# A change to a kernel

A Trainium2 kernel in raw Bass. Each change is traced through the code before it is run; then its result is given, and at the end why.

## The inputs

From the reference program:

~~~python
kernel_name = 'mk_adaln_d1_jaxref_r4_f38356'
_drawn_inputs = setup_inputs
def setup_inputs(seed: int=0):
    np.random.seed(seed)
    _w = jnp.asarray
    def _L0_attn_setup():
        import jax, jax.numpy as jnp
        import numpy as np
        HEADS = 16
        DIM_HEAD = 64
        SCALE = DIM_HEAD ** (-0.5)
        key = jax.random.key(seed)
        k1, k2, k3 = jax.random.split(key, 3)
        B, N, D = (4, 1024, 256)
        inner = HEADS * DIM_HEAD
        x = jax.random.normal(k1, (B, N, D), dtype=jnp.float32)
        w_qkv = jax.random.normal(k2, (D, 3 * inner), dtype=jnp.float32) * D ** (-0.5)
        w_out = jax.random.normal(k3, (inner, D), dtype=jnp.float32) * inner ** (-0.5)
        b_out = jnp.zeros((D,), dtype=jnp.float32)
        return {'x': x, 'w_qkv': w_qkv, 'w_out': w_out, 'b_out': b_out}
    _L0_attn_in = _L0_attn_setup()
    def _L0_ffn_setup():
        import jax, jax.numpy as jnp
        import numpy as np
        B, S, F, E, K = (4, 256, 256, 8, 2)
        H = 4 * F
        key = jax.random.key(seed)
        ks = jax.random.split(key, 7)
        def xavier(k, shape):
            fan_in, fan_out = (shape[-2], shape[-1])
            scale = jnp.sqrt(6.0 / (fan_in + fan_out))
            return jax.random.uniform(k, shape, jnp.float32, -scale, scale)
        return {'x': jax.random.normal(ks[0], (B, S, F), jnp.float32), 'Wg': xavier(ks[1], (F, E)), 'bg': jnp.zeros((E,), jnp.float32), 'W1': xavier(ks[2], (E, F, H)), 'b1': jnp.zeros((E, H), jnp.float32), 'W2': xavier(ks[3], (E, H, F)), 'b2': jnp.zeros((E, F), jnp.float32)}
    _L0_ffn_in = _L0_ffn_setup()
    _L0_c = _w((lambda *s: np.random.randn(*s).astype(np.float32) * 0.05)(1, 256))
    _L0_wmod = _w((lambda *s: np.random.randn(*s).astype(np.float32) * 0.05)(256, 6 * 256) * 256 ** (-0.5))
    _d = {'L0_attn_x': _L0_attn_in['x'], 'L0_attn_w_qkv': _L0_attn_in['w_qkv'], 'L0_attn_w_out': _L0_attn_in['w_out'], 'L0_attn_b_out': _L0_attn_in['b_out'], 'L0_ffn_Wg': _L0_ffn_in['Wg'], 'L0_ffn_bg': _L0_ffn_in['bg'], 'L0_ffn_W1': _L0_ffn_in['W1'], 'L0_ffn_b1': _L0_ffn_in['b1'], 'L0_ffn_W2': _L0_ffn_in['W2'], 'L0_ffn_b2': _L0_ffn_in['b2'], 'L0_c': _L0_c, 'L0_wmod': _L0_wmod}
    _x0 = _d['L0_attn_x']
    _d['L0_attn_x'] = jax.random.normal(jax.random.fold_in(jax.random.key(seed), 1), (1, 4096, 256), dtype=_x0.dtype)
    del _x0
    return _d
def setup_inputs(seed=0):
    import zlib
    import numpy as np
    out = dict(_drawn_inputs(seed))
    spreads = {'L0_attn_b_out': (0.0, 0.32),
     'L0_ffn_bg': (0.0, 0.504),
     'L0_ffn_b1': (0.0, 0.512),
     'L0_ffn_b2': (0.0, 0.417)}
    factors = {}
    for name, (base, spread) in spreads.items():
        noise = np.random.default_rng([zlib.crc32(name.encode()), seed]).standard_normal(out[name].shape)
        drawn = base * np.exp(spread * noise) if base else spread * noise
        out[name] = jnp.asarray(drawn.astype(out[name].dtype))
    for name, factor in factors.items():
        out[name] = (out[name] * factor).astype(out[name].dtype)
    return out
~~~

## The kernel

This version passes the check below. Parts that the changes do not touch are left out, as marked.

~~~python
from contextlib import ExitStack
import concourse.bass as bass
from concourse import mybir
F32 = mybir.dt.float32
F32R = mybir.dt.float32r
BF16 = mybir.dt.bfloat16
I32 = mybir.dt.int32
ALU = mybir.AluOpType
ACT = mybir.ActivationFunctionType
AX = mybir.AxisListType.X
P = 128
N = 4096
D = 256
C = D // P
HD = 1024
J = HD // P
DH = 64
TILES = N // P
ST = 4
SBN = TILES // ST
STOK = ST * P
# ... lines 22 to 24 left out
GT = 8
# ... lines 26 to 29 left out
ROW = D + E + 1
MAXB = N // BT
EPS = 1e-5
SCALE = DH ** -0.5
BIG = 3.0e38
def bc(ap, axis, shape):
    return ap.unsqueeze(axis).to_broadcast(shape)
class Link:
    def __init__(self, eng, sem):
        self.eng, self.sem, self.base, self.n = eng, sem, 0, 0
    def link(self, ins):
        self.n += 1
        ins.then_inc(self.sem, 1)
        self.eng.wait_ge(self.sem, self.base + self.n)
    def link_apart(self, ins, turn):
        self.link(ins)
        self.eng.sem_inc(turn, 1)
# ... lines 47 to 56 left out
def adaln_block(nc, x, w_qkv, w_out, b_out, Wg, bg, W1, b1, W2, b2, cvec, wmod, out):
    ctx = ExitStack()
    with ctx:
        def sb(name, shape, dt, stack=ctx):
            return stack.enter_context(nc.sbuf_tensor(name, shape, dt))
        def sem(name):
            return ctx.enter_context(nc.semaphore(name))
        ps = ctx.enter_context(nc.psum_tensor("ps", [P, 8, 512], F32))
        ident = sb("ident", [P, P], F32)
        before_bf = sb("before_bf", [P, P], BF16)
        ones_bf = sb("ones_bf", [P, P], BF16)
        lane = sb("lane", [P, E], F32)
# ... lines 69 to 74 stand in the diff
        modc = sb("modc", [P, 4, C], F32)
        shift_b = sb("shift_b", [P, C, P], F32)
        gates = sb("gates", [P, 2, D], F32)
        gate_s = sb("gate_s", [P, 2, D], F32)
        gate_m = sb("gate_m", [P, 2, D], F32)
        bo_bc = sb("bo_bc", [P, D], F32)
# ... lines 81 to 87 left out
        counts = sb("counts", [P, E], I32)
        blocks = sb("blocks", [P, E], I32)
        pad_id = sb("pad_id", [P, BI], I32)
        y_w = sb("y_w", [P, BI, E], F32)
        y_id = sb("y_id", [P, BI], I32)
# ... lines 93 to 95 left out
        wv_raw = sb("wv_raw", [P, C, HD], F32)
        wvT = sb("wvT", [P, J, D], F32)
        wout_sb = sb("wout_sb", [P, J, D], F32)
        a_stack = ExitStack()
        wqk_hi = sb("wqk_hi", [P, C, 2 * HD], F32R, a_stack)
        wqk_lo = sb("wqk_lo", [P, C, 2 * HD], F32R, a_stack)
        x_in = sb("x_in", [P, ST, D], F32, a_stack)
        xn = sb("xn", [P, ST, D], F32, a_stack)
# ... lines 104 to 113 stand in the diff
        k_hi = sb("k_hi", [P, 2, ST, P], F32R, a_stack)
        k_lo = sb("k_lo", [P, 2, ST, P], F32R, a_stack)
        q_exp = sb("q_exp", [P, 2, HD], F32, a_stack)
        q_max = sb("q_max", [P, 2, 2 * J], F32, a_stack)
        q_sum = sb("q_sum", [P, 2, 2 * J], F32, a_stack)
        q_rec = sb("q_rec", [P, 2, 2 * J], F32, a_stack)
        ctx_t = sb("ctx_t", [P, P], F32, a_stack)
        k_blk = sb("k_blk", [P, J], F32, a_stack)
        k_nmax = sb("k_nmax", [P, J], F32, a_stack)
        k_dm = sb("k_dm", [P, J], F32, a_stack)
        k_alpha = sb("k_alpha", [P, J], F32, a_stack)
        k_part = sb("k_part", [P, J], F32, a_stack)
        setup_stack = ExitStack()
        wqk_raw = sb("wqk_raw", [P, C, 2 * HD], F32, setup_stack)
# ... lines 128 to 141 left out
        bb_stack = ExitStack()
        ctx_n = sb("ctx_n", [P, J, P], F32, bb_stack)
        cw = sb("cw", [P, J, D], F32, bb_stack)
        fold = sb("fold", [P, C, D], F32, bb_stack)
        fold_hi = sb("fold_hi", [P, C, D], F32R, bb_stack)
        fold_lo = sb("fold_lo", [P, C, D], F32R, bb_stack)
# ... lines 148 to 157 stand in the diff
        rows = sb("rows", [P, 2, GT, ROW], F32, bb_stack)
        probs = sb("probs", [P, GT, E], F32, bb_stack)
        cand = sb("cand", [P, GT, E], F32, bb_stack)
        rest = sb("rest", [P, GT, E], F32, bb_stack)
        pick = sb("pick", [P, 2, GT, E], F32, bb_stack)
        chosen = sb("chosen", [P, GT, E], F32, bb_stack)
        chosen_bf = sb("chosen_bf", [P, GT + 1, E], BF16, bb_stack)
        red = sb("red", [P, GT], F32, bb_stack)
        spot = sb("spot", [P, GT, E], F32, bb_stack)
        spot_k = sb("spot_k", [P, 2, GT], F32, bb_stack)
        spot_i = sb("spot_i", [P, 2, GT, 2], I32, bb_stack)
        bb_stack.close()
# ... lines 170 to 184 left out
        h_store = nc.dram_tensor("h_store", [SBN, 2, P, C, STOK], F32).ap()
        s_c = sem("s_c")
        s_wmod = sem("s_wmod")
        s_wqk = sem("s_wqk")
        s_small = sem("s_small")
        s_fold_in = sem("s_fold_in")
# ... lines 191 to 197 stand in the diff
        s_modr = sem("s_modr")
        s_bgp = sem("s_bgp")
        s_bgr = sem("s_bgr")
        s_whqk = sem("s_whqk")
        s_wlqk = sem("s_wlqk")
# ... lines 203 to 210 stand in the diff
        s_hlo = sem("s_hlo")
        s_hk = sem("s_hk")
        s_hst = sem("s_hst")
        s_kt = sem("s_kt")
# ... lines 215 to 219 left out
        s_klo = sem("s_klo")
        s_ctx = sem("s_ctx")
        s_acc = sem("s_acc")
# ... lines 223 to 236 left out
        s_at = sem("s_at")
        s_x1 = sem("s_x1")
        s_x1out = [sem(f"s_x1out{i}") for i in range(2)]
        s_row = sem("s_row")
# ... lines 241 to 243 left out
        s_lgs = sem("s_lgs")
# ... lines 245 to 247 left out
        s_spot = sem("s_spot")
# ... lines 249 to 266 left out
        s_y = sem("s_y")
# ... lines 268 to 270 left out
        s_turn_dve = sem("s_turn_dve")
# ... lines 272 to 275 left out
        TWO = 2
        FOUR = 4
# ... lines 278 to 281 left out
        CREDIT = 16
        KT, TR, CX = 4, 6, 7
        AT, RT, LG, RK = 0, 2, 4, 6
# ... lines 285 to 287 left out
        def three(pairs):
            ops = [(a, b) for (ah, al), (bh, bl) in pairs for a, b in ((ah, bh), (ah, bl), (al, bh))]
            return [(a, b, i == 0, i == len(ops) - 1) for i, (a, b) in enumerate(ops)]
# ... lines 291 to 295 left out
        def experts(eng, reg, body):
            def one(e, par, last):
# ... lines 298 to 312 left out
        def _(sp):
            def wait_reg(s, value):
                sp.wait_ge(s, value)
                sp.sem_inc(s_turn, 1)
            for s in s_x1out:
                sp.sem_inc(s, CREDIT)
            sp.dma_start(c_rows[:, :], cvec.rearrange("a (c p) -> (a c) p", p=P)).then_inc(s_c, 16)
            sp.dma_start(b1_rows[:, :], b1.rearrange("e (m p) -> (e m) p", p=P)).then_inc(s_c, 16)
            sp.dma_start(x_in[:, :, :], x_t[:, 0:ST, :]).then_inc(s_x, 16)
            sp.dma_start(wmod_sb[:, :, :], wmod.rearrange("(c p) n -> p c n", p=P)).then_inc(s_wmod, 16)
            sp.dma_start(wqk_raw[:, :, :], w_qkv[:, 0:2 * HD].rearrange("(c p) n -> p c n", p=P)).then_inc(s_wqk, 16)
            sp.dma_start(bo_bc[:, :], b_out.partition_broadcast(P)).then_inc(s_small, 16)
            sp.dma_start(bg_bc[:, :], bg.partition_broadcast(P)).then_inc(s_small, 16)
            sp.dma_start(wg_raw[:, :, :], Wg.rearrange("(c p) e -> p c e", p=P)).then_inc(s_small, 16)
            sp.dma_start(wv_raw[:, :, :], w_qkv[:, 2 * HD:3 * HD].rearrange("(c p) n -> p c n", p=P)).then_inc(s_fold_in, 16)
            sp.dma_start(wout_sb[:, :, :], w_out.rearrange("(j p) n -> p j n", p=P)).then_inc(s_fold_in, 16)
            def spread(s, load_next, reuse):
                if load_next:
                    wait_reg(s_xn, s + 1)
                    sp.dma_start(x_in[:, :, :], x_t[:, bass.ds((s + 1) * ST, ST), :]).then_inc(s_x, 16)
                if reuse:
                    wait_reg(s_kt, (s - 1) * J)
                wait_reg(s_hlo, (s + 1) * C)
                par = s & 1
                sp.dma_start(h_k[:, bass.ds(par, 1), :, :, :].rearrange("p a b c t -> p (a b c t)").bitcast(F32),
                             h_q[:, :, :, :].rearrange("p b c t -> p (b c t)").bitcast(F32)).then_inc(s_hk, 16)
                sp.dma_start(h_store[bass.ds(s, 1), :, :, :, :].rearrange("a b p c t -> p (a b) (c t)"),
                             h_q[:, :, :, :].rearrange("p b c t -> p b (c t)").bitcast(F32)).then_inc(s_hst, 16)
# ... lines 341 to 345 left out
            sp.wait_ge(s_ctx, SBN * J + TWO)
            sp.wait_ge(s_acc, SBN * J + TWO)
            sp.wait_ge(s_qlo, TILES)
            sp.wait_ge(s_al, SBN * J)
            sp.wait_ge(s_hk, 16 * SBN)
            sp.wait_ge(s_hst, 16 * SBN)
            def load_group(g):
                par = g % 2
                if g >= 2:
                    sp.wait_ge(s_row, (g - 1) * GT)
                    sp.wait_ge(s_at, (g - 1) * GT)
                for part in range(2):
                    for u in range(2):
                        sp.dma_start(h_b[:, par, part, u, :, :].rearrange("p c t -> p (c t)").bitcast(F32),
                                     h_store[2 * g + u, part, :, :, :].rearrange("p c t -> p (c t)")).then_inc(s_hb[par], 16)
                sp.dma_start(x_b[:, par, :, :], x_t[:, g * GT:(g + 1) * GT, :]).then_inc(s_xb[par], 16)
# ... lines 362 to 365 left out
            load_group(1)
            sp.wait_ge(s_pad, 2)
            for g in range(GROUPS):
# ... lines 369 to 375 stand in the diff
            with sp.Fori(0, E) as e:
                n = sp.value_load(counts[0:1, bass.ds(e, 1)], min_val=0, max_val=N)
                sp.dma_start(lists[bass.ds(e * CAP + n, BT), :].rearrange("(p i) c -> p i c", i=BI), pad[:, :, :]).then_inc(s_padw, 16)
# ... lines 379 to 388 left out
            def expert(e, par, nb, last):
# ... lines 390 to 393 left out
                with sp.Fori(0, nb) as b:
# ... lines 395 to 398 left out
            for half in range(2):
                sp.wait_ge(s_x1out[half], 16 * GROUPS + CREDIT)
        @block.gpsimd
        def _(pool):
            for s in s_free:
                pool.sem_inc(s, 1)
            pool.memset(ident[:, :], 0.0).then_inc(s_pool, 1)
            pool.memset(before_bf[:, :], 1.0).then_inc(s_pool, 1)
            pool.wait_ge(s_pool, 2)
            pool.affine_select(out=ident[:, :], in_=ident[:, :], compare_op=ALU.not_equal, fill=1.0,
                               base=0, pattern=[[-1, P]], channel_multiplier=1).then_inc(s_const, 1)
# ... lines 410 to 415 stand in the diff
                      allow_small_or_imprecise_dtypes=True).then_inc(s_const, 1)
            pool.iota(list_next[:, :], pattern=[[CAP, E]], base=0, channel_multiplier=0,
                      allow_small_or_imprecise_dtypes=True).then_inc(s_const, 1)
# ... lines 419 to 428 stand in the diff
                    pool.wait_ge(s_qhi, s * ST + (i + 1))
# ... lines 430 to 435 stand in the diff
                    pool.sem_inc(s_turn_pool, 1)
                    for i in range(GT):
                        for k in range(2):
                            pool.indirect_dma_start(lists[:, :], bass.IndirectOffsetOnAxis(ap=spot_i[:, par, i, k:k + 1], axis=0),
                                                    rows[:, par, i, :], None).then_inc(s_list[par], 16)
                    if par == 1:
                        for q in range(2):
                            pool.wait_ge(s_list[q], gg * LISTED + LISTED)
                            pool.sem_inc(s_free[q], 1)
            for half in range(2):
                pool.wait_ge(s_x1out[half], 16 * GROUPS + CREDIT)
# ... lines 447 to 450 left out
            def expert(e, par, nb, last):
                if not last:
                    pool.wait_ge(s_whi, e * 2 + 3)
                    pool.tensor_tensor(w1_lo[1 - par][:, :, :], w1_raw[:, :, :], w1_hi[1 - par][:, :, :].bitcast(F32), ALU.subtract).then_inc(s_pool, 1)
                    pool.wait_ge(s_whi, e * 2 + 4)
                    pool.tensor_tensor(w2_lo[1 - par][:, :, :], w2_raw[:, :, :], w2_hi[1 - par][:, :, :].bitcast(F32), ALU.subtract).then_inc(s_wlo, 1)
                with pool.Fori(0, nb) as b:
                    gv = now(pool, g)
                    for i in range(BI):
                        pool.wait_ge(s_y, gv * 2 + (i + 1 + TWO))
                        pool.wait_ge(s_added, gv * 32 + (16 * i + DMA2))
                        pool.sem_inc(s_turn_pool, 1)
                        pool.indirect_dma_start(out[:, :], bass.IndirectOffsetOnAxis(ap=y_id[:, i:i + 1], axis=0),
                                                y[:, i, :], None, compute_op=ALU.add).then_inc(s_added, 16)
# ... lines 465 to 467 left out
            pool.sem_inc(s_done, 1)
        @block.scalar
        def _(act):
# ... lines 471 to 481 stand in the diff
                    act.wait_ge(s_q, s * ST)
# ... lines 483 to 488 stand in the diff
                act.activation(q_exp[:, i % 2, :], q_exp[:, i % 2, :], ACT.Exp, scale=SCALE).then_inc(s_qe, 1)
            def q_hi(s, i):
# ... lines 491 to 503 stand in the diff
            q_hi(0, 0)
            q_e(0, 2)
            q_hi(0, 1)
# ... lines 507 to 510 left out
            def body(s, more, more2):
                def k_e(j):
                    act.wait_ge(s_nm, s * J + (j + 1))
                    act.wait_ge(s_kT, s * J + (j - 1 + TWO))
                    act.activation(k_exp[:, j % 2, :], ps[:, KT + j % 2, :], ACT.Exp, bias=k_nmax[:, j:j + 1],
                                   accum_out=k_part[:, j:j + 1]).then_inc(s_ke, 1)
                    act.activation(k_alpha[:, j:j + 1], k_dm[:, j:j + 1], ACT.Exp).then_inc(s_al, 1)
                def k_h(j):
                    act.wait_ge(s_kT, s * J + (j + 1 + TWO))
# ... lines 520 to 528 stand in the diff
                        if j == 2:
                            act.wait_ge(s_ctx, s * J + TWO)
                        for slot, step, i in ((1, q_e, 0), (2, q_e, 1), (3, q_hi, 0), (4, q_e, 2),
# ... lines 532 to 539 stand in the diff
            superblocks(act, body)
            for b in range(4):
                act.wait_ge(s_cw, b + 1)
# ... lines 543 to 554 stand in the diff
                    act.wait_ge(s_lgs, gg * 2 + (par + 1 + TWO))
                    act.activation(probs[:, :, :], probs[:, :, :], ACT.Exp).then_inc(s_pe, 1)
            act.wait_ge(s_counts, 1)
            g = block_counter(act, "g_act")
            def block_hi(n):
                act.wait_ge(s_bt, n + 1 + ONE)
                for c in range(C):
                    last = act.activation(xT_hi[:, c, :], ps[:, XTB, c * BT:(c + 1) * BT], ACT.Identity,
                                          bias=modc[:, 2, c:c + 1], scale=modc[:, 3, c:c + 1])
                last.then_inc(s_bhi, 1)
            block_hi(0)
            def expert(e, par, nb, last):
                with act.Fori(0, nb) as b:
                    gv = now(act, g)
                    for k in range(M // 2):
                        act.wait_ge(s_f1, gv * 4 + (k + 1))
                        act.wait_ge(s_hid, gv * 4 + (k + 1))
                        for m in (2 * k, 2 * k + 1):
                            ins = act.activation(hid[:, m, :], ps[:, k, (m % 2) * BT:(m % 2 + 1) * BT], ACT.Gelu_apprx_tanh,
                                                 bias=b1_col[:, bass.ds(e, 1), m])
                        ins.then_inc(s_gelu, 1)
                    block_hi(gv + 1)
                    act.reg_add(g, g, 1)
            experts(act, g, expert)
        @block.vector
# ... lines 580 to 594 stand in the diff
                    last = dve.bn_stats(ln_s[:, t, :], x_in[:, t, :])
                chain.link_apart(last, s_turn_dve)
                if not (isinstance(s, int) and s == 0):
                    dve.wait_ge(s_xn, s)
                    dve.sem_inc(s_turn_dve, 1)
# ... lines 600 to 620 stand in the diff
                    dve.wait_ge(s_qlo, s * ST + (i - 1))
                b = (i % 2) * 2
                q = ps[:, b:b + 2, :].rearrange("p b (h d) -> p (b h) d", d=DH)
                link(dve.tensor_reduce(q_max[:, i % 2, :], q, AX, ALU.max))
                dve.tensor_tensor(q_exp[:, i % 2, :].rearrange("p (h d) -> p h d", d=DH), q,
                                  bc(q_max[:, i % 2, :], 2, [P, 2 * J, DH]), ALU.subtract).then_inc(s_qs, 1)
            def q_b(s, i):
                dve.wait_ge(s_qe, s * ST + (i + 1))
                link(dve.tensor_reduce(q_sum[:, i % 2, :], q_exp[:, i % 2, :].rearrange("p (h d) -> p h d", d=DH), AX, ALU.add))
# ... lines 630 to 638 left out
            dve.tensor_copy(silu_b[:, :, :], bc(silu_c[:, :], 2, [P, C, P])).then_inc(s_silu, 1)
# ... lines 640 to 644 left out
            link(dve.tensor_copy(modc[:, :, :].rearrange("p k c -> p (k c)"), ps[:, 1, 0:4 * C]))
            link(dve.tensor_scalar(modc[:, 1, :], modc[:, 1, :], 1.0, None, ALU.add))
            link(dve.tensor_scalar(modc[:, 3, :], modc[:, 3, :], 1.0, None, ALU.add))
            dve.tensor_copy(shift_b[:, :, :], bc(modc[:, 2, :], 2, [P, C, P])).then_inc(s_modr, 1)
            g2 = ps[:, 2, :].rearrange("p (k d) -> p k d", d=D)
            dve.tensor_scalar(gate_s[:, :, :], g2, 0.0, 2.0, ALU.is_ge, ALU.mult)
            link(dve.tensor_scalar(gate_m[:, :, :], g2, -1.0, None, ALU.mult))
            link(dve.tensor_tensor(gate_m[:, :, :], gate_m[:, :, :], g2, ALU.max))
            link(dve.tensor_scalar(gate_m[:, :, :], gate_m[:, :, :], 0.25, None, ALU.max))
# ... lines 654 to 661 stand in the diff
            dve.wait_ge(s_small, 48)
            link(dve.tensor_tensor(bo_bc[:, :], bo_bc[:, :], gates[:, 0, :], ALU.mult))
            dve.tensor_tensor(wg_mod[:, :, :], wg_raw[:, :, :], bc(modc[:, 3, :], 2, [P, C, E]), ALU.mult)
            dve.wait_ge(s_bgp, 1)
            dve.tensor_tensor(bg_bc[:, :], bg_bc[:, :], ps[:, 3, 0:E], ALU.add).then_inc(s_bgr, 1)
            for half in range(2):
                dve.wait_ge(s_wvT, half + 1)
                dve.tensor_copy(wvT[:, 4 * half:4 * half + 4, :], ps[:, 4 + 2 * half:6 + 2 * half, :].rearrange("p b (j f) -> p (b j) f", f=D)).then_inc(s_wvTc, 1)
            variance(1)
            q_a(0, 0, False)
            normalise(1, True)
            q_a(0, 1, False)
            q_b(0, 0)
            q_a(0, 2, True)
# ... lines 676 to 683 stand in the diff
            chain.enter(dreg)
            def body(s, more, more2):
                def k_m(j):
                    dve.wait_ge(s_kt, s * J + (j + 1))
                    link(dve.tensor_reduce(k_blk[:, j:j + 1], ps[:, KT + j % 2, :], AX, ALU.max, negate=True))
                    link(dve.scalar_tensor_tensor(k_dm[:, j:j + 1], k_blk[:, j:j + 1], k_nmax[:, j:j + 1], k_nmax[:, j:j + 1], ALU.min, ALU.subtract))
                    dve.tensor_tensor(k_nmax[:, j:j + 1], k_nmax[:, j:j + 1], k_blk[:, j:j + 1], ALU.min).then_inc(s_nm, 1)
                def k_l(j):
                    dve.wait_ge(s_khi, s * J + (j + 1))
                    dve.tensor_tensor(k_lo[:, j % 2, :, :].rearrange("p t e -> p (t e)"), ps[:, TR, :],
                                      k_hi[:, j % 2, :, :].rearrange("p t e -> p (t e)").bitcast(F32), ALU.subtract).then_inc(s_klo, 1)
                def acc(j):
                    dve.wait_ge(s_ctx, s * J + (j + 1 + TWO))
                    dve.wait_ge(s_al, s * J + (j + 1))
                    dve.wait_ge(s_acc, s * J + (j + TWO))
# ... lines 699 to 701 left out
                    dve.tensor_tensor(ctx_acc[:, j, :], ctx_t[:, :], ps[:, CX, P:2 * P], ALU.add).then_inc(s_acc, 1)
                for j in range(J):
# ... lines 704 to 713 left out
                            if j == slot:
                                step()
                    if more2:
                        if j == 3:
# ... lines 718 to 725 stand in the diff
                if not isinstance(s, int) or more:
                    chain.end()
                    chain.begin()
            with dve.Fori(0, SBN - 2) as s:
                chain.begin()
                body(s, True, True)
            chain.begin()
            body(SBN - 2, True, False)
            body(SBN - 1, False, False)
            dve.wait_ge(s_acc, SBN * J + TWO)
            dve.wait_ge(s_khi, SBN * J)
            dve.wait_ge(s_qlo, TILES)
            dve.wait_ge(s_hk, 16 * SBN)
            dve.wait_ge(s_hst, 16 * SBN)
            dve.memset(ctx_n[:, :, :], 0.0)
            link(dve.reciprocal(k_rec[:, :], k_sum[:, :]))
            for h in range(2):
                r = slice(h * DH, (h + 1) * DH)
                last = dve.tensor_tensor(ctx_n[r, :, r], ctx_acc[r, :, r], bc(k_rec[r, :], 2, [DH, J, DH]), ALU.mult)
# ... lines 745 to 770 stand in the diff
                dve.wait_ge(s_lg, (g + 1) * GT + TWO)
                link(dve.tensor_tensor(probs[:, :, :], ps[:, LG + par, 0:GT * E].rearrange("p (t e) -> p t e", e=E),
                                       bc(bg_bc[:, :], 1, shape), ALU.add))
                link(dve.tensor_reduce(red[:, :], probs[:, :, :], AX, ALU.max))
                dve.tensor_tensor(probs[:, :, :], probs[:, :, :], bc(red[:, :], 2, shape), ALU.subtract).then_inc(s_lgs, 1)
                dve.wait_ge(s_pe, g + 1)
                link(dve.tensor_reduce(red[:, :], probs[:, :, :], AX, ALU.add))
                link(dve.reciprocal(red[:, :], red[:, :]))
                link(dve.tensor_tensor(probs[:, :, :], probs[:, :, :], bc(red[:, :], 2, shape), ALU.mult))
                for k, p in ((0, probs), (1, rest)):
                    link(dve.tensor_reduce(red[:, :], p[:, :, :], AX, ALU.max))
                    link(dve.tensor_tensor(cand[:, :, :], p[:, :, :], bc(red[:, :], 2, shape), ALU.is_equal))
                    link(dve.tensor_tensor(cand[:, :, :], cand[:, :, :], bc(lane[:, :], 1, shape), ALU.mult))
                    link(dve.tensor_reduce(red[:, :], cand[:, :, :], AX, ALU.max))
                    link(dve.tensor_tensor(pick[:, k, :, :], cand[:, :, :], bc(red[:, :], 2, shape), ALU.is_equal))
# ... lines 786 to 794 left out
                dve.tensor_tensor(rows[:, par, :, D:D + E], chosen[:, :, :], bc(red[:, :], 2, shape), ALU.mult)
                link(dve.tensor_copy(rows[:, par, :, ROW - 1].bitcast(I32), token_of[:, :]))
                link(dve.tensor_scalar(token_of[:, :], token_of[:, :], float(GT * P), None, ALU.add))
                dve.wait_ge(s_rk, g + 1)
                link(dve.tensor_tensor(spot[:, :, :], ps[:, RK + par, 0:GT * E].rearrange("p (t e) -> p t e", e=E),
                                       bc(list_next[:, :], 1, shape), ALU.add))
                link(dve.tensor_tensor(list_next[:, :], list_next[:, :], ps[:, RK + par, GT * E:(GT + 1) * E], ALU.add))
                for k in range(2):
                    link(dve.tensor_tensor(cand[:, :, :], spot[:, :, :], pick[:, k, :, :], ALU.mult))
                    link(dve.tensor_reduce(spot_k[:, k, :], cand[:, :, :], AX, ALU.add))
                dve.tensor_copy(spot_i[:, par, :, :].rearrange("p t k -> p k t"), spot_k[:, :, :]).then_inc(s_spot, 1)
            chain.end()
            with dve.Fori(0, GROUPS // 2) as gg:
                for par in range(2):
# ... lines 809 to 822 stand in the diff
            dve.wait_ge(s_b2, 16)
            dve.tensor_tensor(b2_bc[:, :, :], b2_bc[:, :, :], bc(gates[:, 1, :], 1, [P, E, D]), ALU.mult)
            def w_hi(par):
                dve.tensor_copy(w1_hi[par][:, :, :], w1_raw[:, :, :]).then_inc(s_whi, 1)
                link(dve.tensor_tensor(w2_raw[:, :, :], w2_raw[:, :, :], bc(gates[:, 1, :], 1, [P, M, D]), ALU.mult))
                dve.tensor_copy(w2_hi[par][:, :, :], w2_raw[:, :, :]).then_inc(s_whi, 1)
            link(dve.tensor_tensor(counts_f[:, :], list_next[:, :], list_start[:, :], ALU.subtract))
            link(dve.tensor_copy(counts[:, :], counts_f[:, :]))
            link(dve.tensor_scalar(counts_f[:, :], counts_f[:, :], float(BT - 1), None, ALU.add))
# ... lines 832 to 834 left out
            dve.sem_inc(s_counts, 1)
# ... lines 836 to 839 left out
            dve.tensor_tensor(w2_lo[0][:, :, :], w2_raw[:, :, :], w2_hi[0][:, :, :].bitcast(F32), ALU.subtract).then_inc(s_wlo, 1)
            g = block_counter(dve, "g_dve")
            for par in range(2):
                dve.wait_ge(s_list[par], G_END)
                dve.wait_ge(s_x1out[par], 16 * GROUPS + CREDIT)
            def block_lo(n):
# ... lines 846 to 852 left out
                dve.tensor_tensor(xT_lo[:, :, :], xT_full[:, :, :], xT_hi[:, :, :].bitcast(F32), ALU.subtract).then_inc(s_blo, 1)
            block_lo(0)
            chain.end()
            def expert(e, par, nb, last_expert):
                if not last_expert:
                    chain.begin()
                    dve.wait_ge(s_wraw, e * 32 + 64)
                    dve.wait_ge(s_f2, now(dve, g) * 2 + TWO)
                    w_hi(1 - par)
                    chain.end()
                with dve.Fori(0, nb) as b:
                    chain.begin()
                    gv = now(dve, g)
                    for k in range(M // 2):
                        dve.wait_ge(s_gelu, gv * 4 + (k + 1 + FOUR))
                        if k == 0:
                            dve.wait_ge(s_f2, gv * 2 + TWO)
                        m = slice(2 * k, 2 * k + 2)
                        link(dve.tensor_copy(hid_hi[:, m, :], hid[:, m, :]))
                        dve.tensor_tensor(hid_lo[:, m, :], hid[:, m, :], hid_hi[:, m, :].bitcast(F32), ALU.subtract).then_inc(s_hid, 1)
                        if k == 0:
# ... lines 874 to 876 left out
                            dve.tensor_copy(y_id[:, :], listed[:, :, ROW - 1].bitcast(I32)).then_inc(s_meta, 1)
                    def rows_out(i):
                        dve.wait_ge(s_f2, gv * 2 + (i + 1 + TWO))
                        dve.wait_ge(s_added, gv * 32 + (16 * i + 16))
                        link(dve.tensor_tensor(y[:, i, :], ps[:, Y0 + i, 0:D], b2_bc[:, bass.ds(e, 1), :].rearrange("p a d -> p (a d)"), ALU.add))
                        dve.tensor_scalar(y[:, i, :], y[:, i, :], y_w[:, i, bass.ds(e, 1)], None, ALU.mult).then_inc(s_y, 1)
# ... lines 883 to 889 left out
        def _(pe):
            for s in (s_kT, s_ctx, s_lg, s_f2):
                pe.sem_inc(s, TWO)
            pe.sem_inc(s_bt, ONE)
            pe.wait_ge(s_const, 1)
# ... lines 895 to 909 left out
            def x_T(s, c, reuse):
                pe.wait_ge(s_xn, s + 1)
                if reuse:
                    pe.wait_ge(s_qs, s * ST - 1)
# ... lines 914 to 916 left out
            def q_mm(s, i, reuse):
                if i == 0:
                    pe.wait_ge(s_hlo, s * C + C)
                if reuse:
                    pe.wait_ge(s_qs, s * ST + (i - 1))
                b = (i % 2) * 2
                tok = slice(i * P, (i + 1) * P)
# ... lines 924 to 943 left out
            pe.wait_ge(s_wlqk, 2)
# ... lines 945 to 950 left out
            def body(s, more, more2):
                def k_mm(j):
                    if j == 0:
                        pe.wait_ge(s_hk, s * 16 + 16)
                    pe.wait_ge(s_ke, s * J + (j - 1 + TWO))
# ... lines 956 to 960 left out
                def k_T(j):
                    pe.wait_ge(s_ke, s * J + (j + 1 + TWO))
                    pe.wait_ge(s_klo, s * J + (j + TWO))
# ... lines 964 to 966 left out
                def c_mm(j):
                    if j == 0:
                        pe.wait_ge(s_qlo, s * ST + ST)
                    pe.wait_ge(s_klo, s * J + (j + 1 + TWO))
                    pe.wait_ge(s_acc, s * J + (j + TWO))
# ... lines 972 to 976 left out
                for j in range(J):
# ... lines 978 to 986 left out
                    if more2 and j >= J - C:
# ... lines 988 to 997 left out
            for c in range(C):
                for j in range(J):
                    pe.wait_ge(s_cwc, j // 2 + 1)
# ... lines 1001 to 1023 stand in the diff
                            last = pe.transpose(ps[:, RT + i % 2, c * P:(c + 1) * P], rows[:, par, i, c * P:(c + 1) * P], ident[:, :])
                        last.then_inc(s_rT, 1)
                        pe.wait_ge(s_rTc, t + 1 + TWO)
                        if i == 0:
                            pe.wait_ge(s_lgs, gg * 2 + (par - 1 + TWO))
# ... lines 1029 to 1032 left out
                    pe.wait_ge(s_ch, gg * 2 + (par + 1))
                    pe.wait_ge(s_spot, gg * 2 + (par - 1 + TWO))
                    pe.matmul(ps[:, RK + par, 0:(GT + 1) * E], before_bf[:, :], chosen_bf[:, :, :], start=True, stop=False)
                    for i in range(GT):
                        last = pe.matmul(ps[:, RK + par, (i + 1) * E:(GT + 1) * E], ones_bf[:, :],
                                         bc(chosen_bf[:, i, :], 1, [P, GT - i, E]), start=False, stop=i == GT - 1)
# ... lines 1039 to 1048 left out
            def expert(e, par, nb, last_expert):
                pe.wait_ge(s_wlo, e + 1)
                pe.sem_inc(s_turn_pe, 1)
                with pe.Fori(0, nb) as b:
# ... lines 1053 to 1063 left out
                    def second(i):
                        pe.wait_ge(s_y, gv * 2 + (i + 1))
                        r = slice(i * P, (i + 1) * P)
                        for m in range(M):
                            if i == 0 and m % 2 == 0:
                                pe.wait_ge(s_hid, gv * 4 + (m // 2 + 1 + FOUR))
# ... lines 1070 to 1094 left out
~~~

## The check

Each version is built for the chip and then run in the instruction-level simulator with its race detector on. The run must end, and the outputs must be finite and agree with the reference within bounds. A version can fail by a data race, a semaphore race, a deadlock, NaN or inf, wrong values, a read of memory that it has not written, or a refusal by the build. The simulator fills memory that was never written with NaN and refuses most reads of bytes that still belong to an earlier tile. The race detector takes semaphore waits and drains, with what follows from them, as order. Queue order serves between TensorE's matmuls and transposes, except in the row-tile case below; on another engine it does not order a compute instruction's write after an earlier compute instruction's read, whatever the distance. It also counts as data races, when nothing orders them, two engines on one PSUM bank and 32-partition quadrant, reads included; two matmuls from different row tiles of one tiling mode into one bank and quadrant; and two Pool instructions in which different Q7 cores both read or both write the same 16 partitions, the cores being counted from each operand's start partition. A wait on an engine's compute instruction covers its earlier compute instructions. Most reads of SBUF or PSUM bytes last written under another tensor's name are refused, padding included.

## Change 1, to the kernel above

~~~diff
--- before.py
+++ after.py
@@ -69,6 +69,7 @@
         list_start = sb("list_start", [P, E], F32)
         list_next = sb("list_next", [P, E], F32)
         token_of = sb("token_of", [P, GT], F32)
+        ones_row = sb("ones_row", [1, P], F32)
         silu_c = sb("silu_c", [P, C], F32)
         silu_t = sb("silu_t", [P, C], F32)
         silu_b = sb("silu_b", [P, C, P], F32)
@@ -104,10 +105,10 @@
         ln_s = sb("ln_s", [P, ST, 6], F32, a_stack)
         ln_a = sb("ln_a", [P, ST, 2], F32, a_stack)
         ln_v = sb("ln_v", [P, ST], F32, a_stack)
-        ln_y = sb("ln_y", [P, ST], F32, a_stack)
+        ln_i = sb("ln_i", [P, ST], I32, a_stack)
         ln_t = sb("ln_t", [P, ST], F32, a_stack)
         ln_r = sb("ln_r", [P, ST], F32, a_stack)
-        h_full = sb("h_full", [P, STOK], F32, a_stack)
+        h_full = sb("h_full", [P, C, STOK], F32, a_stack)
         h_q = sb("h_q", [P, 2, C, STOK], F32R, a_stack)
         h_k = sb("h_k", [P, 2, 2, C, STOK], F32R, a_stack)
         k_exp = sb("k_exp", [P, 2, STOK], F32, a_stack)
@@ -148,10 +149,10 @@
         h_b = sb("h_b", [P, 2, 2, 2, C, STOK], F32R, bb_stack)
         x_b = sb("x_b", [P, 2, GT, D], F32, bb_stack)
         x1 = sb("x1", [P, GT, D], F32, bb_stack)
-        bn_s = sb("bn_s", [P, 6], F32, bb_stack)
+        bn_s = sb("bn_s", [P, GT, 6], F32, bb_stack)
         bn_a = sb("bn_a", [P, GT, 2], F32, bb_stack)
         bn_v = sb("bn_v", [P, GT], F32, bb_stack)
-        bn_y = sb("bn_y", [P, GT], F32, bb_stack)
+        bn_i = sb("bn_i", [P, GT], I32, bb_stack)
         bn_t = sb("bn_t", [P, GT], F32, bb_stack)
         bn_r = sb("bn_r", [P, GT], F32, bb_stack)
         x1T = sb("x1T", [P, 2, D], F32, bb_stack)
@@ -191,7 +192,6 @@
         s_const = sem("s_const")
         s_cT = sem("s_cT")
         s_cTc = sem("s_cTc")
-        s_ln = sem("s_ln")
         s_silu_e = sem("s_silu_e")
         s_silu = sem("s_silu")
         s_mod = sem("s_mod")
@@ -203,8 +203,6 @@
         s_wvT = sem("s_wvT")
         s_wvTc = sem("s_wvTc")
         s_x = sem("s_x")
-        s_var = sem("s_var")
-        s_rs = sem("s_rs")
         s_xn = sem("s_xn")
         s_xt = sem("s_xt")
         s_hhi = sem("s_hhi")
@@ -369,7 +367,7 @@
                 if 1 <= g < GROUPS - 1:
                     load_group(g + 1)
                 for half in range(2):
-                    sp.wait_ge(s_x1, g * GT + half * 4 + 4 + TWO)
+                    sp.wait_ge(s_x1, g * GT + half * 4 + 4 + FOUR)
                     t0 = g * GT + half * 4
                     sp.dma_start(out_t[:, t0:t0 + 4, :], x1[:, half * 4:half * 4 + 4, :]).then_inc(s_x1out[half], 16)
             sp.wait_ge(s_counts, 1)
@@ -410,6 +408,7 @@
             pool.affine_select(out=before_bf[:, :], in_=before_bf[:, :], compare_op=ALU.is_gt, fill=0.0,
                                base=0, pattern=[[1, P]], channel_multiplier=-1).then_inc(s_const, 1)
             pool.memset(ones_bf[:, :], 1.0).then_inc(s_const, 1)
+            pool.memset(ones_row[:, :], 1.0).then_inc(s_const, 1)
             pool.iota(lane[:, :], pattern=[[-1, E]], base=E, channel_multiplier=0,
                       allow_small_or_imprecise_dtypes=True).then_inc(s_const, 1)
             pool.iota(list_start[:, :], pattern=[[CAP, E]], base=0, channel_multiplier=0,
@@ -419,10 +418,11 @@
             pool.iota(token_of[:, :], pattern=[[P, GT]], base=0, channel_multiplier=1,
                       allow_small_or_imprecise_dtypes=True).then_inc(s_const, 1)
             pool.iota(pad_id[:, :], pattern=[[1, BI]], base=N, channel_multiplier=BI).then_inc(s_const, 1)
-            pool.wait_ge(s_whqk, 1)
-            pool.tensor_tensor(wqk_lo[:, :, 0:HD], wqk_raw[:, :, 0:HD], wqk_hi[:, :, 0:HD].bitcast(F32), ALU.subtract).then_inc(s_wlqk, 1)
-            with pool.Fori(0, SBN) as s:
-                for i in range(ST):
+            def h_lo(s, c):
+                pool.wait_ge(s_hhi, s * C + (c + 1))
+                pool.tensor_tensor(h_q[:, 1, c, :], h_full[:, c, :], h_q[:, 0, c, :].bitcast(F32), ALU.subtract).then_inc(s_hlo, 1)
+            def q_parts(s, first, last):
+                for i in range(first, last):
                     pool.wait_ge(s_qr, s * ST + (i + 1))
                     qe = q_exp[:, i % 2, :].rearrange("p (h d) -> p h d", d=DH)
                     pool.tensor_tensor(qe, qe, bc(q_rec[:, i % 2, :], 2, [P, 2 * J, DH]), ALU.mult).then_inc(s_qn, 1)
@@ -430,6 +430,20 @@
                     qh = q_hl[:, bass.ds(s & 1, 1), i, :, :, :].rearrange("p a j l d -> p (a j) l d")
                     pool.tensor_tensor(qh[:, :, 1, :], q_exp[:, i % 2, :].rearrange("p (j d) -> p j d", d=P),
                                        qh[:, :, 0, :].bitcast(F32), ALU.subtract).then_inc(s_qlo, 1)
+            pool.wait_ge(s_whqk, 1)
+            pool.tensor_tensor(wqk_lo[:, :, 0:HD], wqk_raw[:, :, 0:HD], wqk_hi[:, :, 0:HD].bitcast(F32), ALU.subtract).then_inc(s_wlqk, 1)
+            for c in range(C):
+                h_lo(0, c)
+            q_parts(0, 0, 2)
+            for c in range(C):
+                h_lo(1, c)
+            q_parts(0, 2, ST)
+            with pool.Fori(1, SBN - 1) as s:
+                q_parts(s, 0, ST - 1)
+                for c in range(C):
+                    h_lo(s + 1, c)
+                q_parts(s, ST - 1, ST)
+            q_parts(SBN - 1, 0, ST)
             with pool.Fori(0, GROUPS // 2) as gg:
                 for par in range(2):
                     pool.wait_ge(s_spot, gg * 2 + (par + 1 + TWO))
@@ -471,11 +485,6 @@
             act.sem_inc(s_ke, TWO)
             act.sem_inc(s_rTc, TWO)
             act.sem_inc(s_gelu, FOUR)
-            def inverse_root(y, v, count):
-                act.wait_ge(s_var, count)
-                act.activation(y, v, ACT.Ln).then_inc(s_ln, 1)
-                act.wait_ge(s_ln, count)
-                act.activation(y, y, ACT.Exp, scale=-0.5).then_inc(s_rs, 1)
             def h_hi(s, c, buffers_used):
                 act.wait_ge(s_xt, s * C + (c + 1))
                 if buffers_used and c == 0:
@@ -483,6 +492,10 @@
                     act.wait_ge(s_hk, s * 16)
                     act.wait_ge(s_hst, s * 16)
                 act.activation(h_q[:, 0, c, :], ps[:, c, :], ACT.Identity, bias=modc[:, 0, c:c + 1],
+                               scale=modc[:, 1, c:c + 1])
+                if buffers_used:
+                    act.wait_ge(s_hlo, s * C + (c - 1))
+                act.activation(h_full[:, c, :], ps[:, c, :], ACT.Identity, bias=modc[:, 0, c:c + 1],
                                scale=modc[:, 1, c:c + 1]).then_inc(s_hhi, 1)
             def q_e(s, i):
                 act.wait_ge(s_qs, s * ST + (i + 1))
@@ -491,13 +504,11 @@
                 act.wait_ge(s_qn, s * ST + (i + 1))
                 qh = q_hl[:, bass.ds(s & 1, 1), i, :, :, :].rearrange("p a j l d -> p (a j) l d")
                 act.activation(qh[:, :, 0, :], q_exp[:, i % 2, :].rearrange("p (j d) -> p j d", d=P), ACT.Copy).then_inc(s_qhi, 1)
-            inverse_root(ln_y[:, :], ln_v[:, :], 1)
             act.wait_ge(s_cTc, 1)
             act.activation(silu_t[:, :], silu_c[:, :], ACT.Exp, scale=-1.0).then_inc(s_silu_e, 1)
             act.wait_ge(s_modr, 1)
             for c in range(C):
                 h_hi(0, c, False)
-            inverse_root(ln_y[:, :], ln_v[:, :], 2)
             act.wait_ge(s_wqk, 16)
             q_e(0, 0)
             q_e(0, 1)
@@ -520,9 +531,9 @@
                     act.wait_ge(s_ctx, s * J + (j - 1 + TWO))
                     act.activation(k_hi[:, j % 2, :, :].rearrange("p t e -> p (t e)"), ps[:, TR, :], ACT.Copy).then_inc(s_khi, 1)
                 for j in range(J):
-                    k_e(j)
                     if j >= 1:
                         k_h(j - 1)
+                    k_e(j)
                     if j == 0:
                         q_hi(s, 3)
                     if more:
@@ -532,8 +543,6 @@
                                               (5, q_hi, 1), (6, q_e, 3), (7, q_hi, 2)):
                             if j == slot:
                                 step(s + 1, i)
-                    if more2 and j == 4:
-                        inverse_root(ln_y[:, :], ln_v[:, :], s + 3)
                     if more2 and j >= J - C:
                         h_hi(s + 2, j - (J - C), True)
                 k_h(J - 1)
@@ -543,12 +552,7 @@
                 act.activation(cw[:, 2 * b:2 * b + 2, :].rearrange("p j d -> p (j d)"), ps[:, b, :], ACT.Copy).then_inc(s_cwc, 1)
             with act.Fori(0, GROUPS // 2) as gg:
                 for par in range(2):
-                    def root(i):
-                        inverse_root(bn_y[:, i:i + 1], bn_v[:, i:i + 1], gg * 2 * GT + (par * GT + i + 1 + SBN))
-                    root(0)
                     for i in range(GT):
-                        if i < GT - 1:
-                            root(i + 1)
                         act.wait_ge(s_rT, gg * 2 * GT + (par * GT + i + 1))
                         act.wait_ge(s_lg, gg * 2 * GT + (par * GT + i - 1 + TWO))
                         act.activation(x1T[:, i % 2, :], ps[:, RT + i % 2, 0:D], ACT.Copy).then_inc(s_rTc, 1)
@@ -580,15 +584,19 @@
         def _(dve):
             chain = Link(dve, s_dve)
             link = chain.link
-            for s in (s_klo, s_acc, s_x1, s_lgs, s_spot, s_y):
+            for s in (s_klo, s_acc, s_lgs, s_spot, s_y):
                 dve.sem_inc(s, TWO)
             dve.sem_inc(s_hid, FOUR)
+            dve.sem_inc(s_x1, FOUR)
             dve.sem_inc(s_meta, ONE)
-            def newton(r, y, v, t):
-                link(dve.tensor_tensor(t, y, y, ALU.mult))
-                link(dve.tensor_tensor(t, t, v, ALU.mult))
-                link(dve.tensor_scalar(t, t, -0.5, 1.5, ALU.mult, ALU.add))
-                link(dve.tensor_tensor(r, y, t, ALU.mult))
+            def inverse_root(r, v, i, t):
+                link(dve.tensor_scalar(i, v.bitcast(I32), 1, None, ALU.logical_shift_right))
+                link(dve.tensor_scalar(r.bitcast(I32), i, -1.0, float(0x5f3759df), ALU.mult, ALU.add))
+                for _ in range(3):
+                    link(dve.tensor_tensor(t, r, r, ALU.mult))
+                    link(dve.tensor_tensor(t, t, v, ALU.mult))
+                    link(dve.tensor_scalar(t, t, -0.5, 1.5, ALU.mult, ALU.add))
+                    link(dve.tensor_tensor(r, r, t, ALU.mult))
             def variance(s):
                 dve.wait_ge(s_x, s * 16 + 16)
                 for t in range(ST):
@@ -600,21 +608,14 @@
                 for t in range(ST):
                     last = dve.bn_aggr(ln_a[:, t, :], ln_s[:, t, :])
                 link(last)
-                dve.tensor_scalar(ln_v[:, :], ln_a[:, :, 1], EPS, None, ALU.add).then_inc(s_var, 1)
+                link(dve.tensor_scalar(ln_v[:, :], ln_a[:, :, 1], EPS, None, ALU.add))
             def normalise(s, reuse):
-                dve.wait_ge(s_rs, s + 1)
-                newton(ln_r[:, :], ln_y[:, :], ln_v[:, :], ln_t[:, :])
+                inverse_root(ln_r[:, :], ln_v[:, :], ln_i[:, :], ln_t[:, :])
                 if reuse:
                     dve.wait_ge(s_xt, s * C)
                 for t in range(ST):
                     last = dve.tensor_scalar(xn[:, t, :], x_in[:, t, :], ln_a[:, t, 0:1], ln_r[:, t:t + 1], ALU.subtract, ALU.mult)
                 last.then_inc(s_xn, 1)
-            def h_lo(s, c):
-                dve.wait_ge(s_hhi, s * C + (c + 1))
-                if not (isinstance(s, int) and s * C + c == 0):
-                    dve.wait_ge(s_hlo, s * C + c)
-                link(dve.tensor_scalar(h_full[:, :], ps[:, c, :], modc[:, 1, c:c + 1], modc[:, 0, c:c + 1], ALU.mult, ALU.add))
-                dve.tensor_tensor(h_q[:, 1, c, :], h_full[:, :], h_q[:, 0, c, :].bitcast(F32), ALU.subtract).then_inc(s_hlo, 1)
             def q_a(s, i, reuse):
                 dve.wait_ge(s_q, s * ST + (i + 1))
                 if reuse:
@@ -654,8 +655,6 @@
             link(dve.scalar_tensor_tensor(gates[:, :, :], gate_s[:, :, :], 1.0, gate_m[:, :, :], ALU.subtract, ALU.mult))
             dve.wait_ge(s_wqk, 16)
             dve.tensor_copy(wqk_hi[:, :, 0:HD], wqk_raw[:, :, 0:HD]).then_inc(s_whqk, 1)
-            for c in range(C):
-                h_lo(0, c)
             dve.tensor_copy(wqk_hi[:, :, HD:2 * HD], wqk_raw[:, :, HD:2 * HD]).then_inc(s_whqk, 1)
             dve.wait_ge(s_whqk, 2)
             dve.tensor_tensor(wqk_lo[:, :, HD:2 * HD], wqk_raw[:, :, HD:2 * HD], wqk_hi[:, :, HD:2 * HD].bitcast(F32), ALU.subtract).then_inc(s_wlqk, 1)
@@ -676,8 +675,6 @@
             q_b(0, 1)
             q_a(0, 3, True)
             q_b(0, 2)
-            for c in range(C):
-                h_lo(1, c)
             q_b(0, 3)
             dve.wait_ge(s_wlqk, 2)
             dreg = dve.alloc_register("dve_chain")
@@ -718,8 +715,6 @@
                             variance(s + 2)
                         if j == 5:
                             normalise(s + 2, True)
-                        if j >= J - C:
-                            h_lo(s + 2, j - (J - C))
                 k_l(J - 1)
                 acc(J - 2)
                 acc(J - 1)
@@ -745,26 +740,37 @@
             last.then_inc(s_ctxn, 1)
             dve.memset(chosen_bf[:, GT:GT + 1, :], 0.0)
             link(dve.memset(pad[:, :, :], 0.0))
-            dve.wait_ge(s_const, 8)
+            dve.wait_ge(s_const, 9)
             dve.tensor_copy(pad[:, :, ROW - 1].bitcast(I32), pad_id[:, :]).then_inc(s_pad, 1)
             dve.sem_inc(s_pad, 1)
             dve.wait_ge(s_fold, 1)
             link(dve.tensor_tensor(fold[:, :, :], ps[:, 4:6, 0:D], bc(gates[:, 0, :], 1, [P, C, D]), ALU.mult))
             link(dve.tensor_copy(fold_hi[:, :, :], fold[:, :, :]))
             dve.tensor_tensor(fold_lo[:, :, :], fold[:, :, :], fold_hi[:, :, :].bitcast(F32), ALU.subtract).then_inc(s_foldr, 1)
-            def tile(gg, par, i):
-                t = gg * 2 * GT + (par * GT + i)
-                dve.wait_ge(s_at, t + 1)
-                link(dve.tensor_tensor(x1[:, i, :], ps[:, AT + i % 2, 0:D], x_b[:, par, i, :], ALU.add))
-                dve.sem_inc(s_x1, 1)
-                chain.link_apart(dve.bn_stats(bn_s[:, :], x1[:, i, :]), s_turn_dve)
-                link(dve.bn_aggr(bn_a[:, i, :], bn_s[:, :]))
-                dve.tensor_scalar(bn_v[:, i:i + 1], bn_a[:, i, 1:2], EPS, None, ALU.add).then_inc(s_var, 1)
-            def tile_rows(gg, par, i):
-                dve.wait_ge(s_rs, gg * 2 * GT + (par * GT + i + 1 + SBN))
-                one = slice(i, i + 1)
-                newton(bn_r[:, one], bn_y[:, one], bn_v[:, one], bn_t[:, one])
-                dve.tensor_scalar(rows[:, par, i, 0:D], x1[:, i, :], bn_a[:, i, 0:1], bn_r[:, one], ALU.subtract, ALU.mult).then_inc(s_row, 1)
+            def tiles(gg, par):
+                t0 = gg * 2 * GT + par * GT
+                for n in range(GT // 2):
+                    two = slice(2 * n, 2 * n + 2)
+                    if n % 2 == 0:
+                        dve.wait_ge(s_x1out[n // 2], gg * 32 + (16 * par + CREDIT))
+                    dve.wait_ge(s_at, t0 + (2 * n + 2))
+                    dve.tensor_tensor(x1[:, two, :], ps[:, AT + n % 2, :].rearrange("p (i d) -> p i d", d=D),
+                                      x_b[:, par, two, :], ALU.add).then_inc(s_x1, 2)
+                    if n:
+                        dve.wait_ge(s_x1, t0 + (2 * n + FOUR))
+                        for i in (2 * n - 2, 2 * n - 1):
+                            dve.bn_stats(bn_s[:, i, :], x1[:, i, :])
+                dve.wait_ge(s_x1, t0 + (GT + FOUR))
+                for i in (GT - 2, GT - 1):
+                    last = dve.bn_stats(bn_s[:, i, :], x1[:, i, :])
+                chain.link_apart(last, s_turn_dve)
+                for i in range(GT):
+                    last = dve.bn_aggr(bn_a[:, i, :], bn_s[:, i, :])
+                link(last)
+                link(dve.tensor_scalar(bn_v[:, :], bn_a[:, :, 1], EPS, None, ALU.add))
+                inverse_root(bn_r[:, :], bn_v[:, :], bn_i[:, :], bn_t[:, :])
+                for i in range(GT):
+                    dve.tensor_scalar(rows[:, par, i, 0:D], x1[:, i, :], bn_a[:, i, 0:1], bn_r[:, i:i + 1], ALU.subtract, ALU.mult).then_inc(s_row, 1)
             def route(gg, par):
                 shape = [P, GT, E]
                 g = gg * 2 + par
@@ -809,14 +815,7 @@
                     chain.begin()
                     dve.wait_ge(s_xb[par], gg * 16 + 16)
                     dve.wait_ge(s_free[par], gg + 1)
-                    link(dve.tensor_tensor(x_b[:, par, :, :], x_b[:, par, :, :], bc(bo_bc[:, :], 1, [P, GT, D]), ALU.add))
-                    for i in range(GT):
-                        if i % 4 == 0:
-                            dve.wait_ge(s_x1out[i // 4], gg * 32 + (16 * par + CREDIT))
-                        tile(gg, par, i)
-                        if i:
-                            tile_rows(gg, par, i - 1)
-                    tile_rows(gg, par, GT - 1)
+                    tiles(gg, par)
                     route(gg, par)
                     chain.end()
             chain.begin()
@@ -1001,23 +1000,25 @@
                     last = pe.matmul(ps[:, 4 + c, 0:D], wvT[:, j, c * P:(c + 1) * P], cw[:, j, :], start=j == 0, stop=j == J - 1)
             last.then_inc(s_fold, 1)
             pe.wait_ge(s_foldr, 1)
-            def attend(gg, par, i):
-                t = gg * 2 * GT + (par * GT + i)
-                if i == 0:
+            def attend(gg, par, n):
+                t = gg * 2 * GT + (par * GT + 2 * n)
+                if n == 0:
                     pe.wait_ge(s_hb[par], gg * 64 + 64)
-                pe.wait_ge(s_x1, t - 1 + TWO)
-                tok = slice((i % ST) * P, (i % ST + 1) * P)
-                h = h_b[:, par, :, i // ST, :, :]
-                for a, w, st, sp_ in three([((h[:, 0, c, tok], h[:, 1, c, tok]), (fold_hi[:, c, :], fold_lo[:, c, :])) for c in range(C)]):
-                    last = pe.matmul(ps[:, AT + i % 2, 0:D], a, w, start=st, stop=sp_)
-                last.then_inc(s_at, 1)
+                pe.wait_ge(s_x1, t - 2 + FOUR)
+                for i in (2 * n, 2 * n + 1):
+                    tok = slice((i % ST) * P, (i % ST + 1) * P)
+                    h = h_b[:, par, :, i // ST, :, :]
+                    o = ps[:, AT + n % 2, (i % 2) * D:(i % 2 + 1) * D]
+                    for a, w, st, _ in three([((h[:, 0, c, tok], h[:, 1, c, tok]), (fold_hi[:, c, :], fold_lo[:, c, :])) for c in range(C)]):
+                        pe.matmul(o, a, w, start=st, stop=False)
+                    last = pe.matmul(o, ones_row[0:1, :], bo_bc[0:1, :], start=False, stop=True)
+                last.then_inc(s_at, 2)
             with pe.Fori(0, GROUPS // 2) as gg:
                 for par in range(2):
-                    attend(gg, par, 0)
+                    for n in range(GT // 2):
+                        attend(gg, par, n)
                     for i in range(GT):
                         t = gg * 2 * GT + (par * GT + i)
-                        if i < GT - 1:
-                            attend(gg, par, i + 1)
                         pe.wait_ge(s_row, t + 1)
                         pe.wait_ge(s_rTc, t - 1 + TWO)
                         for c in range(C):
~~~

### Trace

1. Hunks in order.
- Adds `ones_row` [1,128] F32. Renames `ln_y`/`bn_y` to I32 `ln_i`/`bn_i`. `h_full` gets a C axis (+2048 B per partition) and `bn_s` a GT axis (+168 B).
- Drops `s_ln`, `s_var`, `s_rs`. SP waits on `s_x1` with seed FOUR.
- Pool: new memset on `s_const`, and `h_lo` moves there, interleaved with `q_parts`.
- ACT: no more Ln/Exp root; `h_hi` also writes `h_full`; `k_h(j - 1)` goes before `k_e(j)`.
- DVE: `inverse_root` by integer seed; `h_lo` removed; `tiles` works in pairs with `then_inc(s_x1, 2)`.
- PE: `attend` writes two tiles per AT bank and adds the bias by a K=1 matmul, `then_inc(s_at, 2)`.

2. Is the root seed sound? `v` is var+EPS, positive. The shift by integer 1 on an I32 view is a raw-bit operation, and in raw-bit mode the Trainium skill's page on DVE scalar operands and state has shifts exact on the 32-bit lane. The second instruction works in fp32: for v=1, i=0x1fc00000=532676608, and 1597463007-532676608 is about 1.0648e9, rounded to a multiple of 64, about 0x3f7759df, or 0.97. An error of some 64 units in 2^23 is harmless in a seed. Three Newton steps take 3.4% to about 2e-3, 5e-6, then fp32 level. Every step is linked.

3. LayerNorm reuse in phase A. `variance(s)` holds `dve.wait_ge(s_xn, s)` before `bn_aggr`, so `ln_a`, `ln_v` and `ln_r` are rewritten only after `normalise(s-1)` has read them. `ln_v` is now linked, which replaces the round trip through ACT.

4. Does `h_full` race between ACT and Pool? `h_hi(s,c)` waits `s_hlo >= s*C+(c-1)`. `h_lo(s-1,c)` is increment (s-1)*2+c+1 = 2s+c-1, exactly that value. Trips: s=2,c=0 needs 3, which is `h_lo(1,0)`; s=7,c=1 needs 14, which is `h_lo(6,1)`. For s=0 the buffer is fresh. The call for s=1 is in left-out lines 507 to 510. Since `h_q` is single-buffered, that call already needed the `s_hk`/`s_hst` waits under the same flag, but its text is not printed.

5. `h_q` low half. Pool writes it after `s_hhi`, and ACT raised that after waiting on `s_q`, `s_hk` and `s_hst`, so PE and DMA readers of the previous block are covered. `s_hhi` hangs on the second activation; a wait on it covers the first, which wrote the high half. SP and PE wait `s_hlo`, which now has Pool as its only incrementer.

6. Banks 0 and 1 in phase A. DVE no longer reads them for `h_lo`; ACT alone reads them twice. PE overwrites them in `q_mm` only after `s_hlo >= s*C+C`, which follows both activations. Closed.

7. Can Pool's new order hang? At loop trip s, Pool does parts 0..2, then `h_lo(s+1)`, then part 3. ACT body s-1 issues `q_hi(s,2)` at j=7 and `h_hi(s+1,c)` at j=6,7, all before `q_hi(s,3)` at j=0 of body s. `h_hi(s+2,0)` at j=6 of body s needs `h_lo(s+1,0)`, which by then needs nothing later. PE `q_mm(s+1)` needs `h_lo(s+1)`, which Pool runs before part 3. So the steady state moves.

8. Prologue: Pool does `h_lo(0)`, parts 0 and 1, `h_lo(1)`, parts 2 and 3. `h_hi(1,0)` needs `s_q` 4, hence `q_mm(0,3)`, which needs `s_qs` 2; x_T(1) needs `s_qs` 3. DVE `q_a(0,3)` needs `s_qlo` 2, met by parts 0 and 1. If the hidden ACT lines put `q_hi(0,2)` before `h_hi(1,·)`, Pool would stall at `h_lo(1,0)` while ACT waits for part 2. Those lines are left out; the printed prologue stops at `q_hi(0, 1)`, consistent with Pool's break after part 1. This stays open without being a finding.

9. Swap of `k_h(j-1)` and `k_e(j)`. `k_h(j-1)` needs k_T(j-1) and an older c_mm. The results of `k_e(j)` are awaited by k_T(j), k_mm(j+2) and, through `s_al`, acc(j). None of these is printed as a need of k_T(j-1). No cycle shows.

10. `s_const`: ident, before, ones_bf, ones_row, lane, list_start, list_next, token_of, pad_id make 9, matching `dve.wait_ge(s_const, 9)`. PE reads `ones_row` after `s_foldr`, which DVE raises after that wait. `bo_bc` was finalised by a linked DVE instruction before it. Both are written under their own names.

11. `s_x1` and `s_at` counts. DVE pair n waits `s_at >= t0+2n+2`; PE adds 2 per pair. PE pair n waits `t-2+FOUR`: t=0 needs 2 and t=2 needs 4, met by the seed; t=4 needs 6, met by pair 0, which frees bank 0; t=8 needs 10, pairs 0..2, so bank 0 is free. SP: g=0, half 0 needs 8, pairs 0 and 1. Total after a group: 4+8, matching half 1. The Trainium skill's overview speaks of compute semaphores going up by 1; is a step of 2 refused? Its semaphore wording for compute reads as the usual step, and no printed builder rule rejects 2. Some risk remains.

12. Two groups in one AT bank. The even tile's first matmul clears the bank's bits, accumulates six products and the bias, and ends. The odd tile's `start=st` then clears bits, not data, per the Trainium skill's PSUM page; the even tile is already complete. The K=1 F32 matmul starts at partition 0 on both operands, as do the full-height ones, so it is not a second row tile of one tiling mode. Its 256 columns fit the bank. It adds the gated bias once, replacing the removed add to `x_b`.

13. `tiles` on DVE. bn_stats of pair n-1 waits `t0+2n+FOUR`, which is that pair's increment. The last pair waits `t0+GT+FOUR`. `bn_aggr` follows the link, `bn_v` and `bn_r` are linked. For the next group, links in `route` come after the rows writes, so `x1`, `bn_a` and `bn_r` are free; `s_x1out` is awaited for each half. The add has one PSUM input. `x_b` is reloaded after `s_row`, which follows its readers.

14. Removed waits and aliasing. `s_qlo` TILES comes from Pool after all `h_lo`, so `h_full` readers end before the later stack is written. ACT's first write there waits on `s_cw`. The space total cannot be formed, as allocations are left out; growth is at most about 2.5 KiB, since `h_full` and `bn_s` are not live together.

15. Weighing: no fault is reached on the printed lines. The riskiest new access is ACT's write of `h_full[:, c, :]` while Pool may still read it, closed by `act.wait_ge(s_hlo, s * C + (c - 1))`. Residual risks are the hidden ACT prologue order, space, and the increment of 2. The forecast is a pass.

Verdict before the run: it passes the check (chance of passing: 77 in 100).

### Result

The version passed the check.

## Why change 1 passed

A near version failed with a data race:

~~~text
RaceCondition: Single-core race (core 0)
READ(x1) without proper synchronization with prior op WRITE(x1) which is DVE instruction #829, but this READ is only synchronized with DVE instructions through #828.
Prior Instruction I-2680 : DVE TensorTensor out=[dt.float32@x1_set:[[2048, 128], [1, 512]]] in=[dt.float32@ps_set:[[4096, 128], [1, 512]], dt.float32@x_b_set:[[4096, 128], [1, 512]]] op=AluOpType.add  update:S[s_x1]+=2
Current Instruction I-2685 : DVE BNStats out=[dt.float32@bn_s_set:[[48, 128], [1, 6]]] in=[dt.float32@x1_set:[[2048, 128], [1, 256]]] 
~~~

From that version to this one:

~~~diff
--- before.py
+++ after.py
@@ -758,8 +758,8 @@
                                       x_b[:, par, two, :], ALU.add).then_inc(s_x1, 2)
                     if n:
+                        dve.wait_ge(s_x1, t0 + (2 * n + FOUR))
                         for i in (2 * n - 2, 2 * n - 1):
                             dve.bn_stats(bn_s[:, i, :], x1[:, i, :])
                 dve.wait_ge(s_x1, t0 + (GT + FOUR))
-                dve.sem_inc(s_turn_dve, 1)
                 for i in (GT - 2, GT - 1):
                     last = dve.bn_stats(bn_s[:, i, :], x1[:, i, :])
~~~

The easiest place to break is the new pairing in `tiles`. A tensor_tensor add writes 512 columns of `x1` with `.then_inc(s_x1, 2)`, and `dve.bn_stats(bn_s[:, i, :], x1[:, i, :])` on the same engine reads them. By the check's stated rule, DVE queue order does not order that read; a wait must. Here `dve.wait_ge(s_x1, t0 + (2 * n + FOUR))` supplies it. With `dve.sem_inc(s_x1, FOUR)` and two per add, n = 1, t0 = 0 needs 6, reached only when pair 0 has landed; n = 3 needs 10, pair 2. `dve.wait_ge(s_x1, t0 + (GT + FOUR))` needs 12, pair 3.

The near version lacks only the in-loop wait; it also has an extra `dve.sem_inc(s_turn_dve, 1)`, which the message does not blame. The message pairs WRITE I-2680, a 512-column add with `S[s_x1]+=2` (DVE #829), with READ I-2685, a 256-column BNStats synchronised "only" through #828, likely at n = 1.

The Trainium skill's VectorE page agrees that a same-engine read-after-write needs a semaphore. It also reports that one intervening DVE op removed the stale read it measured, and the next pair's add intervenes here, so the near version's harm on a chip is unclear (not run).

The trace in hindsight. The forecast was right. Step 13 decided it: it matched "t0+2n+FOUR" to pair n-1's increment, and that wait is the line the near version lacks. Step 15 ranked the `h_full` write as riskier, while the near version broke at `x1`. 

The result settles, for the checker, four doubts left open: the Pool and ACT prologue order in step 8 and the first guard in step 4, both resting on left-out lines; the increment of 2 in step 11; and the space total in step 14. Step 12's reading of the K=1 matmul as no second row tile rested partly on inference, and the run raised no PSUM race there.

To carry over. When linked VectorE steps are regrouped into batches, check for each read of a batch that a wait reaches that batch's own increment or that of a later VectorE compute instruction, or that a drain stands between, with seed and step recounted; queue order on VectorE does not serve the race detector.
